# A change to a kernel

A Trainium2 kernel in raw Bass. Each change is traced through the code before it is run; then its result is given, and at the end why.

## The inputs

From the reference program:

~~~python
kernel_name = 'mk_audio_tower_d2_tok_audfeat512_r4_db443b'
~~~

The reference program's inputs, by name, type and shape:

~~~text
x: float32 [8, 4096, 128]
L0_tok_W: float32 [1, 128]
L0_tok_b: float32 [1]
L0_attn_ln_w: float32 [128]
L0_attn_Wc: float32 [128, 64]
L0_attn_Wqkv: float32 [64, 384]
L0_attn_Wreso: float32 [64, 16]
L0_attn_qn_w: float32 [32]
L0_attn_kn_w: float32 [32]
L0_attn_Wg: float32 [64, 128]
L0_attn_head_decay: float32 [4]
L0_attn_temperature: float32 [1]
L0_attn_Wp: float32 [128, 128]
L0_attn_mem_w: float32 [128]
L0_ffn_Wr: float32 [128, 8]
L0_ffn_br: float32 [8]
L0_ffn_W1: float32 [8, 128, 512]
L0_ffn_b1: float32 [8, 512]
L0_ffn_W2: float32 [8, 512, 128]
L0_ffn_b2: float32 [8, 128]
L1_attn_video_embeds: float32 [128, 64, 128]
L1_attn_Wq: float32 [128, 128]
L1_attn_bq: float32 [128]
L1_attn_Wk: float32 [128, 128]
L1_attn_bk: float32 [128]
L1_attn_Wv: float32 [128, 128]
L1_attn_bv: float32 [128]
L1_attn_Wo: float32 [128, 128]
L1_attn_bo: float32 [128]
L1_ffn_router_w: float32 [128, 8]
L1_ffn_w1: float32 [8, 128, 512]
L1_ffn_b1: float32 [8, 512]
L1_ffn_w2: float32 [8, 512, 128]
L1_ffn_b2: float32 [8, 128]
L1_ffn_gamma: float32 [8, 128]
L1_ffn_beta: float32 [8, 128]
~~~

## The kernel

This version passes the check below. Parts that the changes do not touch are left out, as marked.

~~~python
from contextlib import ExitStack
import numpy as np
import concourse.bass as bass
from concourse import mybir
F32 = mybir.dt.float32
F32R = mybir.dt.float32r
BF16 = mybir.dt.bfloat16
I32 = mybir.dt.int32
U32 = mybir.dt.uint32
ALU = mybir.AluOpType
ACT = mybir.ActivationFunctionType
X = mybir.AxisListType.X
ds = bass.ds
P = 128
B, S, D = 8, 4096, 128
BLOCK, TOP = 128, 16
L = S // BLOCK * TOP
N = B * L
G = N // P
# ... lines 20 to 23 left out
E, F = 8, 512
FC = F // P
# ... lines 26 to 30 left out
SUB = KC // P
SPARE = E * P
ROW = {1: D, 2: D + 2}
SLOT_TILES = {1: G + E, 2: 2 * G + E}
LN_EPS, RMS_EPS = 1e-5, 1e-6
# ... lines 36 to 39 left out
    block = np.zeros((P, H0, V1))
# ... lines 41 to 72 left out
class Steps:
    def __init__(self, engine, semaphore):
        self.engine, self.semaphore, self.base, self.k = engine, semaphore, 0, 0
    def mark(self, instruction):
        instruction.then_inc(self.semaphore, 1)
        self.k += 1
    def wait(self):
        self.engine.wait_ge(self.semaphore, self.base + self.k)
    def wait_apart(self, mark):
        self.wait()
        self.engine.memset(mark, 0.0)
    def then(self, instruction):
        self.mark(instruction)
        self.wait()
    def turn(self, i, per):
        self.outer, self.per = self.base + self.k, per
        self.base, self.k = self.outer + i * per, 0
    def end(self, turns):
        assert self.k == self.per, (self.k, self.per)
        self.base, self.k = self.outer + turns * self.per, 0
class Kept:
    def __init__(self, nc, ctx, has):
        def sb(n, s, d=F32):
            return ctx.enter_context(nc.sbuf_tensor(n, s, d))
# ... lines 97 to 103 left out
        self.result_dram = {k: nc.dram_tensor(f"result{k}", [SPARE + k * N, D], F32).ap() for k in SLOT_TILES}
    def until_attention(self, nc, ctx):
        def sb(n, s, d=F32):
            return ctx.enter_context(nc.sbuf_tensor(n, s, d))
        self.keys = sb("keys", [P, H1 * KEYS], F32R)
        self.values = sb("values", [P, H1, KEYS // P, DH1])
# ... lines 110 to 113 left out
        self.rows = sb("rows", [P, 2, TOP], U32)
# ... lines 115 to 135 left out
        def _(pool):
            pool.sem_clear(range(first.num, last.num + 1))
class LayerNorm:
    def __init__(self, nc, ctx, phase, scale=1.0, eps=LN_EPS):
        sb, _, sem = allocators(nc, ctx, phase)
        self.scale, self.eps = scale, eps
        self.stats, self.mv = sb("stats", [P, G, 6]), sb("mv", [P, G, 2])
        self.square, self.root = sb("square", [P, G]), sb("root", [P, G])
        self.steps, self.square_ready, self.root_ready = sem("norm_steps"), sem("square_ready"), sem("root_ready")
    def roots(self, pool, K, before=None):
# ... lines 146 to 151 left out
    def batch_root(self, pool, K, b):
        part = slice(b * TB, (b + 1) * TB)
        pool.wait_ge(self.square_ready, b + 1)
        inverse_root(pool, K, self.root[:, part], self.square[:, part]).then_inc(self.root_ready, 1)
    def batches(self, dve, hidden, rows, ready, ring=B, used=None, after=None, before=None):
        for b in range(B + 1):
# ... lines 158 to 162 left out
            if b > 0:
# ... lines 164 to 166 left out
                for g in range((b - 1) * TB, b * TB):
                    ins = dve.tensor_scalar(rows[:, g % (ring * TB), 0:D], hidden[:, g, :], self.mv[:, g, 0:1], self.root[:, g:g + 1],
                                            ALU.subtract, ALU.mult)
                ins.then_inc(ready, 1)
            if b < B:
# ... lines 172 to 175 left out
                part = slice(b * TB, (b + 1) * TB)
# ... lines 177 to 182 left out
def select_and_project(nc, a, K):
    with ExitStack() as ctx:
        sb, ps, sem = allocators(nc, ctx, "select")
# ... lines 186 to 207 left out
        consts_in, weights_in = sem("consts_in"), sem("weights_in")
# ... lines 209 to 216 left out
        weights_landed = 16 * (7 + 2 * H1 + 1 + 2)
        x_chunks = a["x"].rearrange("b (k t) d -> (b k) (t d)", t=BLOCK).rearrange("(f p) n -> f p n", p=P)
        emb_rows = a["L1_attn_video_embeds"].rearrange("v f d -> (v f) d").rearrange("(t p) d -> p t d", p=P)
        ident = K.const("ident")
# ... lines 221 to 255 left out
            def _(pool):
                pool.wait_ge(consts_in, 48)
                for c in range(1, CHUNKS, 2):
                    pool.wait_ge(x_in[c % 4], (c // 4 + 1) * 16)
                    pool.wait_ge(chunks_reduced, c + 1)
                    pool.tensor_tensor(prod[:, 1], xbuf[:, c % 4], wtok[:, None, :].to_broadcast(per_token), ALU.mult).then_inc(odd_products, 1)
                    if c > HALF:
                        if c == HALF + 1:
                            pool.wait_ge(rows_back, 16)
                        for g in range((c - HALF - 1) * 2, (c - HALF + 1) * 2):
                            gather_rows(pool, a, K, g, K.gathered)
# ... lines 267 to 377 left out
def retention(nc, a, K):
    with ExitStack() as ctx:
        sb, _, sem = allocators(nc, ctx, "retention")
        qk = sb("qk", [P, G, 2 * D])
        params = sb("params", [P, G, H0, 4])
        square = sb("square", [P, B * TB * 2 * H0])
# ... lines 384 to 399 left out
        rows_in = [sem(f"values_gates_in{i}") for i in range(2)]
# ... lines 401 to 408 left out
        ident = K.const("ident")
        with ExitStack() as inner:
# ... lines 411 to 416 left out
            RING = 2
            rows = sb1("rows", [P, RING * TB, D])
# ... lines 419 to 427 left out
            with nc.Block() as block:
                @block.sync
                def _(sp):
                    sp.dma_start(K.rows_dram.rearrange("(f p r) -> f p r", p=P, r=TOP)[1], K.rows[:, 1]).then_inc(rows_out, 16)
                    sp.wait_ge(rows_out, 16)
                    sp.dma_start(K.rowidx[:, G // 2:G], K.rows_dram.rearrange("(g p) -> p g", p=P)[:, G // 2:G],
                                 allow_slow_non_contiguous=True).then_inc(rows_back, 16)
                    for b in range(B):
                        sp.wait_ge(vg_kept, TB * (b + 1))
                        sp.dma_start(rows_dram[b], vg[:, b % 2].rearrange("p i d -> p (i d)")).then_inc(spilled[b % 2], 16)
                    for s in range(2):
                        sp.wait_ge(spilled[s], 16 * (B // 2))
                @block.gpsimd
                def _(pool):
                    for b in range(B):
                        norm.batch_root(pool, K, b)
                        if 1 <= b <= B // 2:
                            if b == 1:
                                pool.wait_ge(rows_back, 16)
                            late = b + B // 2 - 1
                            for g in range(late * TB, (late + 1) * TB):
                                gather_rows(pool, a, K, g, K.gathered_late[b - 1])
                @block.vector
                def _(dve):
# ... lines 452 to 482 left out
                        steps.then(dve.tensor_tensor(cld[:, 0].rearrange("p (i h) -> p i h", i=TB), K.const("steps")[:, :, None].to_broadcast([P, TB, H0]),
                                                     rate[:, 0:1, :].to_broadcast([P, TB, H0]), ALU.mult))
# ... lines 485 to 492 left out
                    def square_sums(b):
                        dve.wait_ge(qk_copied, 2 * (b + 1))
                        part = qk[:, b * TB:(b + 1) * TB, :].rearrange("p i d -> p (i d)")
# ... lines 496 to 518 left out
                def _(act):
                    def turned(b):
                        act.wait_ge(xnT_ready, b + 1)
                        if b > 0:
                            act.wait_ge(latent_ready, b)
                        act.activation(xnT[:], psT[:, b % 2, :], ACT.Copy).then_inc(xnT_copied, 1)
# ... lines 525 to 560 left out
                def _(pe):
                    pe.wait_ge(weights_ready, 4)
                    def turn_rows(b):
                        pe.wait_ge(xn_ready, b + 1)
                        if b > 1:
                            pe.wait_ge(xnT_copied, b - 1)
                        for i in range(TB):
                            mm = pe.transpose(psT[:, b % 2, i * P:(i + 1) * P], rows[:, (b % RING) * TB + i, :], ident)
                        mm.then_inc(xnT_ready, 1)
# ... lines 570 to 600 left out
        with ExitStack() as inner:
# ... lines 602 to 604 left out
            values = sb2("values", [P, 2, TB, H0, V1])
            swap = sb2("swap", [P, TB * 2 * D])
            turn = sb2("turn", [P, TB * 2 * D])
# ... lines 608 to 614 left out
            ms, root = sb2("ms", [P, 2, 2]), sb2("root", [P, 2, 2])
# ... lines 616 to 625 left out
            with nc.Block() as block:
                @block.sync
                def _(sp):
                    for b in range(B):
                        if b > 1:
                            sp.wait_ge(gr_ready, 2 * (b - 1))
                            sp.wait_ge(values_ready, b - 1)
                        sp.dma_start(vg[:, b % 2].rearrange("p i d -> p (i d)"), rows_dram[b]).then_inc(rows_in[b % 2], 16)
                @block.gpsimd
                def _(pool):
# ... lines 636 to 655 left out
                    def add_rows(p):
                        pool.wait_ge(y_read, p + 1)
                        rows = K.hidden[:, tile_of(p, 0):tile_of(p, 2), :]
# ... lines 659 to 701 left out
                def _(dve):
# ... lines 703 to 721 left out
                    def rotate(b):
# ... lines 723 to 726 left out
                        dve.tensor_tensor(turn[:], turn[:], swap[:], ALU.add).then_inc(added, 1)
                        dve.wait_ge(added, b + 1)
                        by_head = turn[:].rearrange("p (g d) -> p g d", d=DH0)
                        dve.tensor_tensor(by_head, by_head, square[:, b * CHUNK:(b + 1) * CHUNK, None].to_broadcast([P, CHUNK, DH0]), ALU.mult).then_inc(rotated, 1)
                    def finish_features(b):
                        s = b % 2
                        dve.wait_ge(rows_in[s], 16 * (b // 2 + 1))
# ... lines 734 to 738 left out
                        dve.scalar_tensor_tensor(rows_of(b), turn[:], 0.0, low[:], ALU.max, ALU.add).then_inc(features_ready, 1)
# ... lines 740 to 768 left out
                    def finish(p):
                        dve.wait_ge(y_ready, p + 1)
                        dve.wait_ge(gr_ready, p + 1)
                        dve.tensor_tensor(gr[:, p % 2].rearrange("p t d -> p (t d)"), psO[:, 1], gr[:, p % 2].rearrange("p t d -> p (t d)"), ALU.mult).then_inc(y_read, 1)
# ... lines 773 to 866 left out
        clear_semaphores(nc, rows_out, norm.root_ready)
def route_and_mix(nc, a, K, top, out=None):
    last = top == 2
    if last:
        names = {"router": "L1_ffn_router_w", "w1": "L1_ffn_w1", "b1": "L1_ffn_b1", "w2": "L1_ffn_w2", "b2": "L1_ffn_b2"}
    else:
        names = {"router": "L0_ffn_Wr", "w1": "L0_ffn_W1", "b1": "L0_ffn_b1", "w2": "L0_ffn_W2", "b2": "L0_ffn_b2"}
    tiles = SLOT_TILES[top]
    width = ROW[top]
    phase = f"moe{top}"
# ... lines 877 to 883 stand in the diff
        source, target = sb("source", [P, tiles], U32), sb("target", [P, tiles], U32)
        second = sb("second", [P, tiles])
        owner = sb("owner", [1, tiles], I32)
# ... lines 887 to 893 stand in the diff
            normed = sbr("normed", [P, G, width])
            router = sbr("router", [P, E])
            router_bias = sbr("router_bias", [P, E])
            normT = sbr("normT", [P, 2, L])
            logits = sbr("logits", [P, G, E])
            picked = [sbr(f"picked{k}", [P, G, E]) for k in range(top)]
            work, equal = sbr("work", [P, G, E]), sbr("equal", [P, G, E])
# ... lines 901 to 905 left out
            count, first, end = sbr("count", [P, E]), sbr("first", [P, E]), sbr("end", [P, E])
            pairs = sbr("pairs", [P, E, E])
            place = sbr("place", [P, G])
            passed = sbr("passed", [1, tiles, E])
            tile_expert = sbr("tile_expert", [1, tiles])
            PART, HOTS = 4, 2
            parts = top * G // PART
            slots, digits = sbr("slots", [P, top * G], U32), sbr("digits", [P, 2, top * G], U32)
            tile_of, lane_of = sbr("tile_of", [P, top * G]), sbr("lane_of", [P, top * G])
            lane_hot, tile_token = sbr("lane_hot", [P, HOTS, PART, P], F32R), sbr("tile_token", [P, HOTS, PART, tiles], F32R)
            token1, filled = sbr("token1", [P, tiles]), sbr("filled", [P, tiles])
# ... lines 917 to 925 left out
            lanes_ready, tokens_ready, hots_used = sem("lanes_ready"), sem("tokens_ready"), sem("hots_used")
            with nc.Block() as block:
                @block.sync
                def _(sp):
                    sp.dma_start(router[:], a[names["router"]]).then_inc(router_in, 16)
                    if last:
                        sp.dma_start(gamma[:].rearrange("p e d -> p (e d)"), everywhere(a["L1_ffn_gamma"].rearrange("e d -> (e d)"), E * D)).then_inc(weights_in, 16)
# ... lines 933 to 939 stand in the diff
                        sp.dma_start(b1[:, c, :], a[names["b1"]][:, c * P:(c + 1) * P].rearrange("e p -> p e"),
                                     allow_slow_non_contiguous=True).then_inc(weights_in, 16)
                    table = K.normed_dram[top].rearrange("(g p) d -> p g d", p=P)
                    if last:
                        sp.wait_ge(shares_kept, 2)
                    for q in range(4):
                        part = slice(q * (G // 4), (q + 1) * (G // 4))
                        sp.wait_ge(norm_ready, 2 * (q + 1))
                        sp.dma_start(table[:, part, :], normed[:, part, :]).then_inc(table_out, 16)
                    sp.wait_ge(table_out, 64)
                @block.scalar
                def _(act):
                    act.nop().then_inc(normT_copied, 2)
                    for b in range(B):
                        act.wait_ge(normT_ready, b + 1)
                        act.wait_ge(logits_ready, b + 1)
                        act.activation(normT[:, b % 2, :], psT[:, b % 2, :], ACT.Copy).then_inc(normT_copied, 1)
                    if last:
                        act.wait_ge(peaks_apart, 1)
                        act.activation(share[:, 1, :], share[:, 0, :], ACT.Exp).then_inc(gates_exped, 1)
                @block.gpsimd
                def _(pool):
                    norm.roots(pool, K)
                @block.tensor
                def _(pe):
                    pe.wait_ge(router_in, 16 if last else 32)
                    pe.nop().then_inc(logits_ready, 2)
                    def turn_rows(b):
                        pe.wait_ge(norm_ready, b + 1)
                        pe.wait_ge(normT_copied, b + 1)
                        for i in range(TB):
                            mm = pe.transpose(psT[:, b % 2, i * P:(i + 1) * P], normed[:, b * TB + i, 0:D], ident)
                        mm.then_inc(normT_ready, 1)
# ... lines 973 to 1001 left out
                def _(dve):
# ... lines 1003 to 1006 left out
                    steps.mark(dve.tensor_copy(before[:], K.const("before")))
                    steps.mark(dve.memset(all_ones[:], 1.0))
                    norm.batches(dve, K.hidden, normed, norm_ready)
                    dve.wait_ge(router_in, 16 if last else 32)
# ... lines 1011 to 1025 left out
                    if last:
                        dve.tensor_tensor(picks[:], picked[0][:], picked[1][:], ALU.add).then_inc(picks_ready, 1)
                        dve.tensor_tensor(share[:, 0, :], peak[:, 1, :], peak[:, 0, :], ALU.subtract).then_inc(peaks_apart, 1)
# ... lines 1029 to 1033 left out
                        dve.tensor_tensor(normed[:, :, D + 1], share[:, 1, :], share[:, 0, :], ALU.subtract).then_inc(shares_kept, 1)
# ... lines 1035 to 1064 left out
                    steps.then(dve.tensor_tensor(passed[:], K.const("lane")[0:1, 0:tiles, None].to_broadcast([1, tiles, E]),
                                                 end[0:1, None, :].to_broadcast([1, tiles, E]), ALU.is_ge))
                    steps.then(dve.tensor_reduce(tile_expert[:], passed[:], X, ALU.add))
                    steps.then(dve.tensor_scalar(tile_expert[:], tile_expert[:], float(E - 1), None, ALU.min))
                    steps.then(dve.tensor_copy(owner[:], tile_expert[:]))
                    spare = K.const("spare")[:, 0:tiles]
                    dve.wait_ge(hots_used, parts)
                    steps.then(dve.tensor_copy(token1[:], psI[:, 0, 0:tiles]))
                    if last:
                        steps.mark(dve.tensor_scalar(second[:], psI[:, 1, 0:tiles], 1.0, None, ALU.min))
                        steps.then(dve.tensor_tensor(token1[:], psI[:, 1, 0:tiles], token1[:], ALU.add))
                    steps.mark(dve.tensor_scalar(source[:], token1[:], -1.0, 0.0, ALU.add, ALU.max))
                    steps.then(dve.tensor_scalar(filled[:], token1[:], 1.0, None, ALU.min))
                    if last:
                        steps.then(dve.scalar_tensor_tensor(token1[:], second[:], float(N), token1[:], ALU.mult, ALU.add))
                    steps.then(dve.scalar_tensor_tensor(token1[:], token1[:], float(SPARE - 1), spare, ALU.add, ALU.subtract))
                    steps.then(dve.tensor_tensor(token1[:], token1[:], filled[:], ALU.mult))
# ... lines 1082 to 1256 stand in the diff
    with ExitStack() as inner:
        sbb, _, sem = allocators(nc, inner, phase + "back")
        back = sbb("back", [P, 2, G, D])
        back_in, added, stored = [sem(f"back_in{q}") for q in range(4)], sem("added"), sem("stored")
        QT = G // 4
        with nc.Block() as block:
            @block.sync
            def _(sp):
                for q in range(4):
                    part = slice(q * QT, (q + 1) * QT)
                    for k in range(2):
                        tokens = K.result_dram[2][SPARE + k * N:SPARE + (k + 1) * N, :].rearrange("(g p) d -> p g d", p=P)
                        sp.dma_start(back[:, k, part, :], tokens[:, part, :]).then_inc(back_in[q], 16)
                rows_out = out.rearrange("b (i p) d -> p (b i) d", p=P)
                for q in range(4):
                    part = slice(q * QT, (q + 1) * QT)
                    sp.wait_ge(added, 2 * (q + 1))
                    sp.dma_start(rows_out[:, part, :], K.hidden[:, part, :]).then_inc(stored, 16)
                sp.wait_ge(stored, 64)
            @block.vector
            def _(dve):
                for q in range(4):
                    part = slice(q * QT, (q + 1) * QT)
                    dve.wait_ge(back_in[q], 32)
                    for k in range(2):
                        rows = K.hidden[:, part, :]
                        dve.tensor_tensor(rows, rows, back[:, k, part, :], ALU.add).then_inc(added, 1)
                        dve.wait_ge(added, q * 2 + k + 1)
def cross_attention(nc, a, K):
    with ExitStack() as ctx:
        sb, ps, sem = allocators(nc, ctx, "cross")
        ident = K.const("ident")
# ... lines 1289 to 1301 left out
        with ExitStack() as inner:
            sbn, psn, _ = allocators(nc, inner, "crossnorm")
            norm = LayerNorm(nc, inner, "crossnorm")
            rows = sbn("rows", [P, G, D])
# ... lines 1306 to 1308 left out
            with nc.Block() as block:
                @block.sync
                def _(sp):
                    tokens = K.result_dram[1][SPARE:SPARE + N, :].rearrange("(g p) d -> p g d", p=P)
                    for b in range(B):
                        part = slice(b * TB, (b + 1) * TB)
                        sp.dma_start(back[:, part, :], tokens[:, part, :]).then_inc(back_in[b], 16)
                @block.vector
                def _(dve):
                    def landed(b):
                        dve.wait_ge(rows_added, b + 1)
                    dve.memset(qT[:, B * L:(B + 1) * L], 0.0).then_inc(tail_set, 1)
                    dve.tensor_copy(ident_r[:], ident).then_inc(tail_set, 1)
                    norm.batches(dve, K.hidden, rows, norm_ready, before=landed)
                @block.gpsimd
                def _(pool):
                    def add_rows(b):
                        part = slice(b * TB, (b + 1) * TB)
                        pool.wait_ge(back_in[b], 16)
                        pool.tensor_tensor(K.hidden[:, part, :], K.hidden[:, part, :], back[:, part, :], ALU.add).then_inc(rows_added, 1)
                    norm.roots(pool, K, add_rows)
                @block.tensor
                def _(pe):
                    for b in range(B):
                        pe.wait_ge(norm_ready, b + 1)
                        pe.wait_ge(normT_copied, b + 1)
                        for i in range(TB):
                            mm = pe.transpose(psT[:, b % 2, i * P:(i + 1) * P], rows[:, b * TB + i, :], ident)
                        mm.then_inc(normT_ready, 1)
                @block.scalar
                def _(act):
                    act.nop().then_inc(normT_copied, 2)
                    with act.Fori(0, B // 2) as it:
                        for s in range(2):
                            b = it * 2 + s
                            act.wait_ge(normT_ready, b + 1)
                            act.activation(qT[:, ds(b * L, L)], psT[:, s, :], ACT.Copy).then_inc(normT_copied, 1)
        with ExitStack() as inner:
# ... lines 1347 to 1353 left out
            turned = sba("turned", [P, 2, SUB, H1, 2, P])
# ... lines 1355 to 1368 left out
                return shifted_on[SHIFTED_BY[j]].index(j) + 1
            def per_step(j):
                return len(shifted_on[SHIFTED_BY[j]])
            def steps_of(engine, step):
                def run(i, p):
                    for s in range(FIRST):
                        step(i, p, s, s % 4, s // 4)
# ... lines 1376 to 1384 stand in the diff
                    step(B // 2, 0, s, s % 4, s // 4)
            def index(i, p, s):
                return (i * 2 + p) * STEPS + s
            def quarter(i, p, q):
                return (i * 2 + p) * (STEPS // 4) + q
            def exists(n):
                return not isinstance(n, int) or 0 <= n < B * STEPS
            def videos(ap):
                return ap.rearrange("p (v f) -> p v f", f=FR)
            with nc.Block() as block:
                @block.sync
                def _(sp):
                    keys = K.keys[:].rearrange("p (part n) -> p part n", part=2)
                    def load(slot, c, uses):
                        if uses is not None:
                            sp.wait_ge(logits_ready, uses * 8)
                        for h in range(H1):
                            for part in range(2):
                                sp.dma_start(key_ring[part * DH1:(part + 1) * DH1, slot, h, :].bitcast(F32),
                                             keys[head_rows(h), part, ds(c * KC, KC)].bitcast(F32)).then_inc(keys_in[slot], 16)
                        if uses is not None:
                            sp.wait_ge(chunks_mixed, uses * 2)
                        sp.dma_start(value_ring[:, slot].rearrange("p h t e -> p h (t e)"),
                                     K.values[:, :, ds(c * SUB, SUB), :].rearrange("p h t e -> p h (t e)")).then_inc(values_in[slot], 16)
# ... lines 1409 to 1418 left out
                def _(pe):
# ... lines 1420 to 1444 left out
                    def mix(n, q, k, run, first):
# ... lines 1446 to 1448 left out
                        if first:
                            pe.wait_ge(run_copied, run + 1)
# ... lines 1451 to 1456 left out
                    def step(i, p, s, k, q4):
                        n, run = index(i, p, s), i * 2 + p
                        q = quarter(i, p, q4)
                        early = s if isinstance(s, int) else None
                        if exists(n):
                            if early == 0:
                                pe.wait_ge(q_highs, run * 2 + 2)
                                pe.wait_ge(q_lows, run * 2 + 2)
# ... lines 1465 to 1479 left out
                        if exists(n) and early in (1, 3):
                            if early == 3:
                                pe.wait_ge(q_lows, run * 2 + 3)
# ... lines 1483 to 1490 left out
                def _(dve):
                    def low(p, h, count):
                        dve.wait_ge(q_highs, count)
                        dve.scalar_tensor_tensor(q_low[p][h][:], psQ[:], K.bq2[:, h:h + 1], q_high[p][h][:].bitcast(F32),
                                                 ALU.add, ALU.subtract).then_inc(q_lows, 1)
# ... lines 1496 to 1500 left out
                    def subtract(n, parity, pair, reused):
# ... lines 1502 to 1513 left out
                    def invert(n, parity):
                        chunk = slice(4 * parity, 4 * parity + 4)
                        dve.wait_ge(summed, 2 * n + 2)
                        dve.reciprocal(scales[:, chunk, :], sums[:, chunk, :]).then_inc(scales_ready, 1)
# ... lines 1518 to 1534 left out
                def _(act):
# ... lines 1536 to 1538 left out
                    def exponentials(n, parity, pair):
                        for j in (2 * pair, 2 * pair + 1):
# ... lines 1541 to 1547 left out
                            else:
                                act.wait_ge(maxima_ready, 2 * n + (pair + 1))
                                for v in range(VC):
                                    video = slice(v * FR, (v + 1) * FR)
                                    ins = act.activation(into[:, video], psL[:, j, video], ACT.Exp, bias=maxima[:, j, v:v + 1].bitcast(F32))
                                ins.then_inc(exped, 1)
                    def copy_turned(n, parity, pair):
                        for j in (2 * pair, 2 * pair + 1):
                            h, t = unit(j)
                            act.wait_ge(turned_ready, 4 * n + (j + 1))
                            act.activation(turned[:, parity, :, h, t, :],
                                           psT[:, j % 2, :].rearrange("p (k q) -> p k q", k=SUB), ACT.Copy).then_inc(turned_copied, 1)
# ... lines 1560 to 1596 left out
        with ExitStack() as inner:
            _, pso, _ = allocators(nc, inner, "crossout")
            psY = pso("psY", [P, 2, H1, 512])
            bias_added, out_ready, out_added = sem("bias_added"), sem("out_ready"), sem("out_added")
            with nc.Block() as block:
                @block.gpsimd
                def _(pool):
                    for b in range(B):
                        rows = K.hidden[:, b * TB:(b + 1) * TB, :]
                        pool.tensor_tensor(rows, rows, K.bo_all[:, None, :].to_broadcast([P, TB, D]), ALU.add).then_inc(bias_added, 1)
                @block.tensor
                def _(pe):
                    for b in range(B):
                        if b > 1:
                            pe.wait_ge(out_added, b - 1)
                        for m in range(TB // H1):
                            for side in range(2):
                                at = b * L + side * (L // 2) + m * P
                                for h in range(H1):
                                    mm = pe.matmul(psY[:, b % 2, h, m * D:(m + 1) * D], mixedT[head_rows(h), at:at + P], K.wo2[head_rows(h), side, :],
                                                   start=(side == 0), stop=(side == 1), skip_group_check=True)
                        mm.then_inc(out_ready, 1)
                @block.vector
                def _(dve):
                    for b in range(B):
                        dve.wait_ge(bias_added, b + 1)
                        dve.wait_ge(out_ready, b + 1)
                        rows = K.hidden[:, b * TB:(b + 1) * TB, :].rearrange("p (h m) d -> p h (m d)", h=H1)
                        dve.tensor_tensor(rows, rows, psY[:, b % 2, :, 0:TB // H1 * D], ALU.add).then_inc(out_added, 1)
def audio_tower(nc, a, out):
    with ExitStack() as ctx:
        K = Kept(nc, ctx, a)
# ... lines 1629 to 1651 left out
~~~

## The check

Each version is built for the chip and then run in the instruction-level simulator with its race detector on. The run must end, and the outputs must be finite and agree with the reference within bounds. A version can fail by a data race, a semaphore race, a deadlock, NaN or inf, wrong values, a read of memory that it has not written, or a refusal by the build. The simulator fills memory that was never written with NaN and refuses most reads of bytes that still belong to an earlier tile.

## Change 1, to the kernel above

~~~diff
--- before.py
+++ after.py
@@ -877,7 +877,6 @@
     with ExitStack() as ctx:
         sb, ps, sem = allocators(nc, ctx, phase)
         ident = K.const("ident")
-        w1 = sb("w1", [P, E, F])
         w2 = sb("w2", [P, E, FC, D])
         b1 = sb("b1", [P, FC, E])
         b2 = sb("b2", [P, E, D])
@@ -887,7 +886,7 @@
         if last:
             gamma, beta = sb("gamma", [P, E, D]), sb("beta", [P, E, D])
         router_in, weights_in, bias_set = sem("router_in"), sem("weights_in"), sem("bias_set")
-        weights_landed = 16 * ((2 if last else 0) + 3 + FC)
+        weights_landed = 16 * ((2 if last else 0) + 2 + FC)
         with ExitStack() as inner:
             sbr, psr, _ = allocators(nc, inner, phase + "route")
             norm = LayerNorm(nc, inner, phase + "norm")
@@ -933,7 +932,6 @@
                         sp.dma_start(beta[:].rearrange("p e d -> p (e d)"), everywhere(a["L1_ffn_beta"].rearrange("e d -> (e d)"), E * D)).then_inc(weights_in, 16)
                     else:
                         sp.dma_start(router_bias[:], everywhere(a["L0_ffn_br"], E)).then_inc(router_in, 16)
-                    sp.dma_start(w1[:], a[names["w1"]].rearrange("e d f -> d e f")).then_inc(weights_in, 16)
                     sp.dma_start(w2[:], a[names["w2"]].rearrange("e (c p) d -> p e c d", p=P)).then_inc(weights_in, 16)
                     sp.dma_start(b2[:].rearrange("p e d -> p (e d)"), everywhere(a[names["b2"]].rearrange("e d -> (e d)"), E * D)).then_inc(weights_in, 16)
                     for c in range(FC):
@@ -1082,175 +1080,173 @@
                     steps.then(dve.tensor_tensor(target[:], token1[:], spare, ALU.add))
         with ExitStack() as inner:
             sbe, pse, _ = allocators(nc, inner, phase + "mix")
-            RING = 8
+            RING, KEEP, HELD, W1S = 8, 5, 3, 4
+            used = tiles - 1
             assert RING <= E
             rows = sbe("rows", [P, RING, width])
-            KEEP = 4 if last else 2
             rowsT = sbe("rowsT", [P, KEEP, P])
-            w1_tile = sbe("w1_tile", [P, 2, F])
-            hidT = sbe("hidT", [P, 2, F])
+            w1_tile = sbe("w1_tile", [P, W1S, F])
+            hidT = sbe("hidT", [P, HELD, F])
             result = sbe("result", [P, RING, D])
-            stats, mv = sbe("stats", [P, 6]), sbe("mv", [P, 2, 2])
-            square, root, pause = sbe("square", [P, 2]), sbe("root", [P, 2]), sbe("pause", [P, 1])
-            inverse, scale = sbe("inverse", [P, 1]), sbe("scale", [P, 2])
-            psX = pse("psX", [P, 2, 512])
-            psH, psY = pse("psH", [P, 2, F]), pse("psY", [P, 2, 512])
+            ROOTS = 4
+            stats, mv = sbe("stats", [P, 2, 6]), sbe("mv", [P, ROOTS, 2])
+            square, root = sbe("square", [P, ROOTS]), sbe("root", [P, ROOTS])
+            inverse, scale = sbe("inverse", [P, ROOTS]), sbe("scale", [P, RING])
+            psX = pse("psX", [P, 2, 2, 256])
+            psH, psY = pse("psH", [P, HELD, F]), pse("psY", [P, HELD, 512])
             rows_in = [sem(f"rows_in{i}") for i in range(RING)]
+            w1_in = [sem(f"w1_in{i}") for i in range(W1S)]
             result_out = [sem(f"result_out{i}") for i in range(RING)]
-            rowsT_ready, rowsT_copied, w1_copied = sem("rowsT_ready"), sem("rowsT_copied"), sem("w1_copied")
+            rowsT_ready, rowsT_copied = sem("rowsT_ready"), sem("rowsT_copied")
             hid_ready, hidT_done = sem("hid_ready"), sem("hidT_done")
-            mixed_ready, mixed_used, result_ready, mix_steps = sem("mixed_ready"), sem("mixed_used"), sem("result_ready"), sem("mix_steps")
-            square_ready, root_ready = sem("mix_square_ready"), sem("mix_root_ready")
-            turns = tiles // RING
-            MARKS = 6 if last else 0
-            def experts(engine, first, n):
-                _, values = nc.values_load_multi_w_load_instructions(owner[0:1, ds(first, n)], engines=(engine.engine,),
+            mixed_ready, mixed_used, result_ready = sem("mixed_ready"), sem("mixed_used"), sem("result_ready")
+            mix_steps, finish_steps = sem("mix_steps"), sem("finish_steps")
+            square_ready, root_ready, scaled, rows_used = sem("mix_square_ready"), sem("mix_root_ready"), sem("mix_scaled"), sem("rows_used")
+            def expert(engine, t):
+                _, values = nc.values_load_multi_w_load_instructions(owner[0:1, t:t + 1], engines=(engine.engine,),
                                                                      min_val=0, max_val=E - 1,
                                                                      skip_runtime_bounds_check_because="the counts are held to 0 to E - 1 where they are made")
-                return list(values)
+                return list(values)[0]
+            def turned(t):
+                return psX[:, t % 2, t // 2 % 2, 0:P]
             with nc.Block() as block:
+                @block.sync
+                def _(sp):
+                    for t in range(used):
+                        e = expert(sp, t)
+                        if t >= W1S:
+                            sp.wait_ge(hid_ready, t - W1S + 1)
+                        sp.dma_start(w1_tile[:, t % W1S, :], a[names["w1"]].rearrange("e d f -> (e d) f")[ds(e * D, D), :]).then_inc(w1_in[t % W1S], 16)
                 @block.gpsimd
                 def _(pool):
                     def gather(t):
                         pool.indirect_dma_start(rows[:, t % RING, :], None, K.normed_dram[top],
                                                 bass.IndirectOffsetOnAxis(ap=source[:, t:t + 1], axis=0)).then_inc(rows_in[t % RING], 16)
+                    def scatter(t):
+                        pool.wait_ge(result_ready, t + 1)
+                        pool.indirect_dma_start(K.result_dram[top], bass.IndirectOffsetOnAxis(ap=target[:, t:t + 1], axis=0),
+                                                result[:, t % RING, :], None).then_inc(result_out[t % RING], 16)
+                    BEHIND = 4 if last else 2
                     for t in range(RING):
                         gather(t)
-                    for t in range(tiles):
-                        pool.wait_ge(result_ready, t + 1)
-                        if t + RING < tiles:
+                    for t in range(used + BEHIND):
+                        if t + RING < used:
+                            pool.wait_ge(rows_used if last else rowsT_ready, t + 1)
                             gather(t + RING)
-                        pool.indirect_dma_start(K.result_dram[top], bass.IndirectOffsetOnAxis(ap=target[:, t:t + 1], axis=0),
-                                                result[:, t % RING, :], None).then_inc(result_out[t % RING], 16)
+                        if t >= BEHIND:
+                            scatter(t - BEHIND)
                     for n in range(RING):
-                        pool.wait_ge(result_out[n], 16 * turns)
+                        pool.wait_ge(result_out[n], 16 * len(range(n, used, RING)))
                 @block.tensor
                 def _(pe):
-                    def turn_rows(s, turn):
-                        pe.wait_ge(rows_in[s], (turn + 1) * 16)
-                        pe.transpose(psX[:, s % 2, 0:P], rows[:, s, 0:D], ident).then_inc(rowsT_ready, 1)
-                    def first_product(t, s, bank_used):
-                        pe.wait_ge(w1_copied, t + 1)
-                        if bank_used:
-                            pe.wait_ge(hidT_done, t - 1)
+                    def turn_rows(t):
+                        pe.wait_ge(rows_in[t % RING], 16 * (t // RING + 1))
+                        if t >= 4:
+                            pe.wait_ge(rowsT_copied, t - 3)
+                        pe.transpose(turned(t), rows[:, t % RING, 0:D], ident).then_inc(rowsT_ready, 1)
+                    def first_product(t):
+                        pe.wait_ge(rowsT_copied, t + 1)
+                        pe.wait_ge(w1_in[t % W1S], 16 * (t // W1S + 1))
+                        if t >= HELD:
+                            pe.wait_ge(hidT_done, t - HELD + 1)
                         for c in range(FC):
                             part = slice(c * P, (c + 1) * P)
-                            mm = pe.matmul(psH[:, s % 2, part], w1_tile[:, s % 2, part], rowsT[:, s % KEEP, :],
+                            mm = pe.matmul(psH[:, t % HELD, part], w1_tile[:, t % W1S, part], rowsT[:, t % KEEP, :],
                                            start=True, stop=True, skip_group_check=True)
                         mm.then_inc(hid_ready, 1)
-                    def second_product(t, s, e, bank_used):
+                    def second_product(t):
+                        e = expert(pe, t)
                         pe.wait_ge(hidT_done, t + 1)
-                        if bank_used:
-                            pe.wait_ge(mixed_used if last else result_ready, t - 1)
+                        if t >= HELD:
+                            pe.wait_ge(mixed_used if last else result_ready, t - HELD + 1)
                         for c in range(FC):
-                            mm = pe.matmul(psY[:, s % 2, 0:D], hidT[:, s % 2, c * P:(c + 1) * P],
+                            mm = pe.matmul(psY[:, t % HELD, 0:D], hidT[:, t % HELD, c * P:(c + 1) * P],
                                            w2[:].rearrange("p e c d -> p (e c d)")[:, ds(e * (FC * D) + c * D, D)],
                                            start=(c == 0), stop=(c == FC - 1 and not last))
                         if last:
-                            mm = pe.matmul(psY[:, s % 2, 0:D], rowsT[:, s % KEEP, :], ident, start=False, stop=True)
+                            mm = pe.matmul(psY[:, t % HELD, 0:D], rowsT[:, t % KEEP, :], ident, start=False, stop=True)
                         mm.then_inc(mixed_ready, 1)
-                    def turn(first, it, opening, closing):
-                        for s in range(RING):
-                            t = first + s
-                            pe.wait_ge(rowsT_copied, t + 1)
-                            if s < RING - 1:
-                                turn_rows(s + 1, it)
-                            elif not closing:
-                                turn_rows(0, it + 1)
-                            first_product(t, s, s >= 2 or not opening)
-                            if s >= 2 or not opening:
-                                second_product(t - 2, (s - 2) % RING, experts(pe, t - 2, 1)[0], s >= 4 or not opening)
                     pe.wait_ge(weights_in, weights_landed)
-                    turn_rows(0, 0)
-                    turn(0, 0, True, False)
-                    with pe.Fori(1, turns - 1) as it:
-                        turn(it * RING, it, False, False)
-                    turn((turns - 1) * RING, turns - 1, False, True)
-                    second_product(tiles - 2, RING - 2, experts(pe, tiles - 2, 1)[0], True)
-                    second_product(tiles - 1, RING - 1, experts(pe, tiles - 1, 1)[0], True)
+                    for t in range(2):
+                        turn_rows(t)
+                    for t in range(used + 2):
+                        if t + 2 < used:
+                            turn_rows(t + 2)
+                        if t < used:
+                            first_product(t)
+                        if t >= 2:
+                            second_product(t - 2)
                 @block.scalar
                 def _(act):
-                    def rows_copy(t, s, e):
+                    def rows_copy(t):
                         act.wait_ge(rowsT_ready, t + 1)
-                        act.activation(rowsT[:, s % KEEP, :], psX[:, s % 2, 0:P], ACT.Copy).then_inc(rowsT_copied, 1)
-                        act.activation(w1_tile[:, s % 2, :], w1[:].rearrange("p e f -> p (e f)")[:, ds(e * F, F)], ACT.Copy).then_inc(w1_copied, 1)
-                    def activate(t, s, e, used):
+                        if t >= KEEP:
+                            act.wait_ge(mixed_ready if last else hid_ready, t - KEEP + 1)
+                        act.activation(rowsT[:, t % KEEP, :], turned(t), ACT.Copy).then_inc(rowsT_copied, 1)
+                    def activate(t):
+                        e = expert(act, t)
                         act.wait_ge(hid_ready, t + 1)
-                        if used:
-                            act.wait_ge(mixed_ready, t - 1)
+                        if t >= HELD:
+                            act.wait_ge(mixed_ready, t - HELD + 1)
                         flat = b1[:].rearrange("p c e -> p (c e)")
                         for c in range(FC):
-                            ins = act.activation(hidT[:, s % 2, c * P:(c + 1) * P], psH[:, s % 2, c * P:(c + 1) * P], ACT.Relu,
+                            ins = act.activation(hidT[:, t % HELD, c * P:(c + 1) * P], psH[:, t % HELD, c * P:(c + 1) * P], ACT.Relu,
                                                  bias=flat[:, ds(e + c * E, 1)])
                         ins.then_inc(hidT_done, 1)
-                    def deviation(t, s):
-                        if last:
-                            act.wait_ge(square_ready, t + 1)
-                            act.activation(root[:, s % 2:s % 2 + 1], square[:, s % 2:s % 2 + 1], ACT.Sqrt).then_inc(root_ready, 1)
+                    def deviation(t):
+                        act.wait_ge(square_ready, t + 1)
+                        act.activation(root[:, t % ROOTS:t % ROOTS + 1], square[:, t % ROOTS:t % ROOTS + 1], ACT.Sqrt).then_inc(root_ready, 1)
+                    def weigh(t):
+                        act.wait_ge(scaled, t + 1)
+                        res = result[:, t % RING, :]
+                        act.activation(res, res, ACT.Copy, scale=scale[:, t % RING:t % RING + 1]).then_inc(result_ready, 1)
+                    ROOT_AT, WEIGH_AT = 4, 6
                     act.wait_ge(weights_in, weights_landed)
-                    e = experts(act, 0, RING)
-                    rows_copy(0, 0, e[0])
-                    for s in range(1, RING):
-                        rows_copy(s, s, e[s])
-                        activate(s - 1, s - 1, e[s - 1], s >= 3)
-                        if s >= 3:
-                            deviation(s - 3, s - 3)
-                    with act.Fori(1, turns) as it:
-                        for s in range(RING):
-                            t = it * RING + s
-                            e = experts(act, t - 1, 2)
-                            rows_copy(t, s, e[1])
-                            activate(t - 1, s - 1, e[0], True)
-                            deviation(t - 3, s + 1)
-                    e = experts(act, tiles - 1, 1)
-                    activate(tiles - 1, 1, e[0], True)
-                    for s in range(3):
-                        deviation(tiles - 3 + s, s + 1)
+                    for t in range(used + (WEIGH_AT if last else 1)):
+                        if t < used:
+                            rows_copy(t)
+                        if 1 <= t <= used:
+                            activate(t - 1)
+                        if last and 0 <= t - ROOT_AT < used:
+                            deviation(t - ROOT_AT)
+                        if last and t >= WEIGH_AT:
+                            weigh(t - WEIGH_AT)
                 @block.vector
                 def _(dve):
-                    steps = Steps(dve, mix_steps)
+                    steps, later = Steps(dve, mix_steps), Steps(dve, finish_steps)
                     def of_expert(table, e):
                         return table[:].rearrange("p e d -> p (e d)")[:, ds(e * D, D)]
-                    def begin(t, s, e, turn):
-                        res, mixed = result[:, s, :], psY[:, s % 2, 0:D]
+                    def begin(t, e):
+                        s, r = t % RING, t % ROOTS
+                        res = result[:, s, :]
                         dve.wait_ge(mixed_ready, t + 1)
-                        if turn is not None:
-                            dve.wait_ge(result_out[s], turn * 16)
-                        if not last:
-                            dve.tensor_tensor(res, mixed, of_expert(b2, e), ALU.add).then_inc(result_ready, 1)
-                            return
-                        ins = dve.tensor_tensor(res, mixed, of_expert(b2, e), ALU.add)
-                        ins.then_inc(mixed_used, 1)
-                        dve.wait_ge(mixed_used, t + 1)
-                        steps.mark(dve.bn_stats(stats[:], res))
-                        steps.wait_apart(pause[:])
-                        steps.then(dve.bn_aggr(mv[:, s % 2, :], stats[:]))
-                        dve.tensor_scalar(square[:, s % 2:s % 2 + 1], mv[:, s % 2, 1:2], RMS_EPS, None, ALU.add).then_inc(square_ready, 1)
-                    def finish(t, s, e):
+                        if t >= RING:
+                            dve.wait_ge(result_out[s], 16 * (t // RING))
+                        dve.tensor_tensor(res, psY[:, t % HELD, 0:D], of_expert(b2, e), ALU.add).then_inc(mixed_used if last else result_ready, 1)
                         if not last:
                             return
-                        res = result[:, s, :]
+                        dve.scalar_tensor_tensor(scale[:, s:s + 1], second[:, t:t + 1], rows[:, s, D + 1:D + 2], rows[:, s, D:D + 1],
+                                                 ALU.mult, ALU.add).then_inc(rows_used, 1)
+                        dve.wait_ge(mixed_used, t + 1)
+                        steps.then(dve.bn_stats(stats[:, t % 2, :], res))
+                        steps.then(dve.bn_aggr(mv[:, r, :], stats[:, t % 2, :]))
+                        dve.tensor_scalar(square[:, r:r + 1], mv[:, r, 1:2], RMS_EPS, None, ALU.add).then_inc(square_ready, 1)
+                    def finish(t, e):
+                        r = t % ROOTS
+                        res = result[:, t % RING, :]
                         dve.wait_ge(root_ready, t + 1)
-                        steps.mark(dve.reciprocal(inverse[:], root[:, s % 2:s % 2 + 1]))
-                        steps.mark(dve.scalar_tensor_tensor(scale[:, s % 2:s % 2 + 1], second[:, ds(t, 1)], rows[:, s, D + 1:D + 2], rows[:, s, D:D + 1], ALU.mult, ALU.add))
-                        steps.then(dve.scalar_tensor_tensor(res, res, mv[:, s % 2, 0:1], of_expert(gamma, e), ALU.subtract, ALU.mult))
-                        steps.then(dve.scalar_tensor_tensor(res, res, inverse[:], of_expert(beta, e), ALU.mult, ALU.add))
-                        dve.tensor_scalar(res, res, scale[:, s % 2:s % 2 + 1], None, ALU.mult).then_inc(result_ready, 1)
+                        later.mark(dve.reciprocal(inverse[:, r:r + 1], root[:, r:r + 1]))
+                        later.then(dve.scalar_tensor_tensor(res, res, mv[:, r, 0:1], of_expert(gamma, e), ALU.subtract, ALU.mult))
+                        dve.scalar_tensor_tensor(res, res, inverse[:, r:r + 1], of_expert(beta, e), ALU.mult, ALU.add).then_inc(scaled, 1)
+                    FINISH_AT = 2
                     dve.wait_ge(weights_in, weights_landed)
-                    e = experts(dve, 0, RING)
-                    for s in range(RING):
-                        begin(s, s, e[s], None)
-                        if s > 0:
-                            finish(s - 1, s - 1, e[s - 1])
-                    with dve.Fori(1, turns) as it:
-                        steps.turn(it - 1, RING * MARKS)
-                        for s in range(RING):
-                            t = it * RING + s
-                            e = experts(dve, t - 1, 2)
-                            begin(t, s, e[1], it)
-                            finish(t - 1, (s - 1) % RING, e[0])
-                    steps.end(turns - 1)
-                    finish(tiles - 1, RING - 1, experts(dve, tiles - 1, 1)[0])
+                    owners = []
+                    for t in range(used + (FINISH_AT if last else 0)):
+                        if t < used:
+                            owners.append(expert(dve, t))
+                            begin(t, owners[t])
+                        if last and t >= FINISH_AT:
+                            finish(t - FINISH_AT, owners[t - FINISH_AT])
         if last:
             add_back(nc, K, phase, out)
 def add_back(nc, K, phase, out):
@@ -1376,9 +1372,7 @@
                     with engine.Fori(0, (STEPS - FIRST) // 4) as it:
                         for k in range(4):
                             step(i, p, it * 4 + (FIRST + k), k, it + FIRST // 4)
-                for p in range(2):
-                    run(0, p)
-                with engine.Fori(1, B // 2) as i:
+                for i in range(B // 2):
                     for p in range(2):
                         run(i, p)
                 for s in range(LAG):
~~~

### Trace

1. The hunks in order.
- H1: the resident SBUF tensor `w1` is removed.
- H2: `weights_landed` drops by one DMA.
- H3: the `w1` load on `weights_in` is removed.
- H4: the mix block is unrolled over `used = tiles - 1`, with KEEP 5, HELD 3, W1S 4, ROOTS 4. It adds a sync queue loading `w1_tile` on `w1_in`, reshapes `psX` to `[P, 2, 2, 256]`, gives `psH` and `psY` 3 slots, and adds `rows_used`, `scaled`, `finish_steps`, `weigh` on ScalarE and a delayed scatter.
- H5: the outer `Fori` of the attention steps becomes a Python loop.

2. Numbers. L = 32·16 = 512, N = 4096, G = 32, FC = 4. `tiles` is 40 (top 1) or 72 (top 2), so `used` is 39 or 71.

3. H1 to H3. The loads left on `weights_in` are w2, b2, four b1 parts and, when `last`, gamma and beta: 6 or 8. The formula gives 2 + 4 and 2 + 2 + 4, so the counts agree.

4. Can tile `tiles - 1` hold tokens? The tokens fill G tiles (2G for top 2) exactly. With each expert padded to whole tiles, the total padding is a multiple of 128 and at most 8·127 = 1016, hence at most 896, or 7 tiles. That gives 39 and 71, equal to `used`. The lines that form `first` and `end` are left out.

5. PSUM space and banks. `psX` is 2·2·256·4 = 4096 bytes, two banks. `psH` takes 3 banks and `psY` 3, eight in all, which fits. `turned(t)` is bank `t % 2`, half `t // 2 % 2`: t = 0, 1, 2, 3 give (0,0), (1,0), (0,1), (1,1), and t = 4 returns to (0,0). Tiles t and t + 2 therefore share one bank at different columns.

6. Is the transpose of t + 2 kept apart from ScalarE's read of t? The order on TensorE is `turn_rows(0)`, `turn_rows(1)`, then for t = 0 `turn_rows(2)` ahead of `first_product(0)`. `turn_rows(2)` waits only on `rows_in[2]` ≥ 16, because `if t >= 4` is false. It writes bank 0, columns 256 to 383, on all partitions. `rows_copy(0)` waits for `rowsT_ready` ≥ 1 and reads bank 0, columns 0 to 127. No TensorE wait before that transpose names `rowsT_copied`, and ScalarE does not wait for `rowsT_ready` ≥ 3. The two accesses are unordered.

7. Later trips. `turn_rows(3)` comes after `first_product(0)`, which waited for `rowsT_copied` ≥ 1. That covers copy 0 but not copy 1, which reads bank 1 where tile 3 writes. For t = 20, `turn_rows(20)` waits for `rowsT_copied` ≥ 17 (copy 16, the same half), and the preceding `first_product(17)` waited for ≥ 18 (copy 17). Copy 18, in bank 0, needs 19 and stays open. The last transpose, 38, stands against copy 36 in the same way. The removed `turn` waited `rowsT_copied` ≥ t + 1 before transposing t + 1, so copy t − 1 of that bank had finished; that guard is gone. The Trainium skill, "PSUM — Partial Sum Buffer", states that a TensorE write and a ScalarE read of one bank and quadrant collide even at disjoint columns, and that guards must go by bank and not by address. This is a bank conflict on every tile from 2 on.

8. `w1_tile`. The DMA into slot `t % 4` waits for `hid_ready` ≥ t − 3, the matmuls of tile t − 4. The reader waits for `w1_in[t % 4]` ≥ 16·(t // 4 + 1): 16 at t = 0, and 160 at t = 38 for slot 2, which gets ten loads. One load per semaphore is in flight at a time. The source rows `e·128` to `e·128 + 127` lie within 1024, since `owner` is capped at 7. The ring holds.

9. `rowsT`, `hidT`, `psH`, `psY`. Copy t waits for the last reader of tile t − 5: `mixed_ready` when `last`, otherwise `hid_ready`. `first_product(t)` waits for `hidT_done` ≥ t − 2, the read of bank `t % 3` by tile t − 3. `activate(t)` waits for `mixed_ready` ≥ t − 2. `second_product(t)` waits for the VectorE add of tile t − 3. Each slot of `psH` and `psY` is a whole bank, so these waits guard by bank.

10. `rows`. Gather t + 8 waits for `rows_used` ≥ t + 1 (last) or `rowsT_ready` ≥ t + 1. `rows_used` follows `mixed_ready` t + 1, which follows copy t and the transpose of t. Both readers are covered.

11. `result` and the small tensors.
- `begin(t)` waits for `result_out[s]` ≥ 16·(t // 8), the scatter of t − 8, which followed `weigh(t − 8)`. That also frees `scale[:, s]`.
- `weigh` waits on `scaled`, which comes after the `scale` write and two intervening `steps.then` waits.
- `square` slot r is rewritten at t + 4, after `finish(t)` waited for `root_ready` ≥ t + 1.
- `root` slot r is rewritten after `square_ready` ≥ t + 5, which follows the `later.then` of `finish(t)`.
- `inverse` slot r is rewritten four finishes later, behind several `later.then` waits.
- Final waits for `used` = 39: slots 0 to 6 get 5 scatters and slot 7 gets 4, matching `len(range(n, used, RING))`.

12. Deadlock when `last`? ScalarE trip τ needs `mixed_ready` τ − 3, `square_ready` of tile τ − 4 and `scaled` of tile τ − 6. TensorE trip τ − 2 produces `second_product(τ − 4)` and needs only copy τ − 2 and `activate(τ − 4)`, both earlier. `finish(τ − 6)` runs in VectorE trip τ − 4 and needs `deviation(τ − 6)` from ScalarE trip τ − 2. GpSimd issues gather t + 8 after `scatter(t − 5)`, which needs ScalarE trip t + 1, hence only tiles well below t + 8. The scatter of t − 8 needs `rows_used` of tile t − 4, which precedes `begin(t)`. Every wait points backwards.

13. Registers. `expert` is now called once per tile in unrolled code on four engines, and `owners` keeps a value alive for two trips on VectorE. The Trainium skill does not say how many registers the builder can give, so nothing is counted against the change here.

14. H5. With `i` an int, `exists(n)` evaluates wherever `s` is an int. For i in 0 to 3 the index n lies below B·STEPS, while a negative lagged index can only arise at i = 0, which was already static. The bodies of `step` are mostly left out.

15. Weighing. Counts, rings and progress close on printed lines. The open fault is steps 6 and 7: a TensorE transpose and a ScalarE copy in one `psX` bank with nothing ordering them, first at `turn_rows(2)` against `rows_copy(0)` in the top-1 mix, and repeated on every tile. The bytes are disjoint, so a detector going only by address would let the run pass, which leaves a real chance of a pass. The forecast is a data race by PSUM bank conflict.

Verdict before the run: it fails with a data race (chance of passing: 30 in 100).

### Result

The version failed with a data race.

~~~text
PsumBankConflict: PSUM bank conflict (core 0): PE WRITE(moe1mix_psX) and the earlier Activation READ(moe1mix_psX) both use PSUM bank 0, partitions 0-31, and nothing orders them: the earlier instruction is Activation instruction #271 and engine PE is only synchronized with Activation instructions through #270.
Prior Instruction I-5855 : ACT Activation wait:S[moe1_rowsT_ready]>=1 out=[dt.float32@moe1mix_rowsT_set:[[640, 128], [1, 128]]] in=[dt.float32@moe1mix_psX_set:[[1024, 128], [1, 128]], 0, 1, 0] func=ActivationFunctionType.Copy  update:S[moe1_rowsT_copied]++1
Current Instruction I-4189 :  PE Matmult wait:S[moe1_rows_in2]>=16 out=[dt.float32@moe1mix_psX_set+256:[[1024, 128], [1, 128]]] in=[dt.float32@consts_set:[[1147, 128], [1, 128]], dt.float32@moe1mix_rows_set+256:[[1024, 128], [1, 128]]] start_tensor_calc=True stop_tensor_calc=True is_transpose=True tile_size=(128, 128) tile_position=(0, 0)  update:S[moe1_rowsT_ready]++1
~~~

## Trying a fix

Steps 6 and 7 found this: PE's Matmult waiting on `moe1_rows_in2` is `turn_rows(2)`, and Activation #271, unordered beyond #270, is `rows_copy(0)`, both in `psX` bank 0. `turn_rows(t)` must wait for copy t - 2, count t - 1, whichever half it writes.

~~~diff
--- before.py
+++ after.py
@@ -1142,6 +1142,6 @@
                     def turn_rows(t):
                         pe.wait_ge(rows_in[t % RING], 16 * (t // RING + 1))
-                        if t >= 4:
-                            pe.wait_ge(rowsT_copied, t - 3)
+                        if t >= 2:
+                            pe.wait_ge(rowsT_copied, t - 1)
                         pe.transpose(turned(t), rows[:, t % RING, 0:D], ident).then_inc(rowsT_ready, 1)
                     def first_product(t):
~~~

`turn_rows(t + 2)` now waits for copy t, the last read of its bank, and copy t + 2 still waits for that transpose. `first_product(t)` demands the same count just afterwards, and copy t needs only TensorE trips up to t - 2, so no cycle arises. `psH` and `psY` are guarded by bank. The remaining risk lies in the later top-2 mix and the unrolled attention steps, where the failed run may never have arrived. Chance of passing: 83 in 100.

The patched version passed the check.

The pass confirms that the wait for copy t - 2 closes the conflict and that the top-2 mix and the unrolled attention steps hold in the simulator; the patched version was not run on a chip. The patch cures the fault and keeps the rest of the change. It gives up the overlap of transpose t with copy t - 2, so the two halves of each `psX` bank no longer let TensorE run further ahead than one slot per bank would.

## Why change 1 failed

The rule that decides the case comes from the Trainium skill, "PSUM — Partial Sum Buffer": two engines in one bank and quadrant must be ordered, even at disjoint columns. Before the change, `turn` waited for `rowsT_copied` ≥ t + 1 ahead of transposing t + 1, which protected both banks. A chip would be harmed whenever the two accesses overlap: that page reports `PSUM_COLLISION`, status 1004 and wrong reads (not run for this kernel).

The trace in hindsight. Steps 5 and 6 decided it, naming the exact pair, bank and columns; step 7 supplied the rule.

Step 12 is false in "needs only copy τ − 2 and `activate(τ − 4)`": that trip also waits on `rows_in` for tile τ, on `w1_in` for tile τ − 2 and on `mixed_used` ≥ τ − 6. These also point backwards, so its conclusion stands. Its "The scatter of t − 8 needs `rows_used` of tile t − 4" holds only for t up to 66: from GpSimd trip 63 on no gather is left and that wait is skipped, which only removes a wait.

The message settles step 15's doubt: the detector goes by bank and partitions. The run also settles step 13, since the build accepted the `expert` calls. Steps 4 and 14 rested on left-out lines; the patched version leaves that code as the change made it and passed. For step 4 that run tries only the drawn inputs, not the worst padding.

To carry over. When a change packs several ring slots into one PSUM bank or lets TensorE run further ahead, map each slot to its bank and quadrants and check that the writer is ordered against every other engine's access to that bank and quadrant, not only to that slot.
